# A change to a kernel

A Trainium2 kernel in raw Bass. Each change is traced through the code before it is run; then its result is given, and at the end why.

## The inputs

From the reference program:

~~~python
kernel_name = 'mk_early_fusion_embed_d1_tok_img256_r4_931b13'
~~~

The reference program's inputs, by name, type and shape:

~~~text
x: float32 [64, 1, 84, 84]
x_txt: int32 [64, 128]
L0_tok_weight: float32 [1600, 64]
L0_tok_bias: float32 [64]
L0_txt_leaf_ids: int32 [2048, 8]
L0_txt_op_ids: int32 [2048, 7]
L0_txt_comp_emb: float32 [256, 64]
L0_txt_op_emb: float32 [64, 64]
L0_txt_W_bin: float32 [192, 64]
L0_txt_b_bin: float32 [64]
L0_txt_gamma: float32 [64]
L0_txt_beta: float32 [64]
L0_attn_w_qkv: float32 [192, 64]
L0_attn_b_qkv: float32 [192]
L0_attn_w_proj: float32 [64, 64]
L0_attn_b_proj: float32 [64]
L0_attn_scale: float32 []
L0_attn_riem_scale: float32 []
L0_attn_grassman_scale: float32 []
L0_attn_bn_gamma: float32 [24]
L0_attn_bn_beta: float32 [24]
L0_attn_bn_mean: float32 [24]
L0_attn_bn_var: float32 [24]
L0_attn_conv_w: float32 [8, 24]
L0_attn_conv_b: float32 [8]
L0_ffn_Wr: float32 [64, 8]
L0_ffn_W1s: float32 [64, 256]
L0_ffn_b1s: float32 [256]
L0_ffn_W2s: float32 [256, 64]
L0_ffn_b2s: float32 [64]
L0_ffn_W1p: float32 [8, 64, 256]
L0_ffn_b1p: float32 [8, 256]
L0_ffn_W2p: float32 [8, 256, 64]
L0_ffn_b2p: float32 [8, 64]
~~~

## The kernel

This version passes the check below. Parts that the changes do not touch are left out, as marked.

~~~python
from contextlib import ExitStack
import concourse.bass as bass
from concourse import mybir
F32 = mybir.dt.float32
BF16 = mybir.dt.bfloat16
I32 = mybir.dt.int32
ACT = mybir.ActivationFunctionType
ALU = mybir.AluOpType
AX = mybir.AxisListType
P = 128
D = 64
B = 64
PAIRS = B // 2
TXT, TOK = 128, 5
N = TXT + TOK
NP = 136
H, HD = 8, 8
QB = HD
G = 2 * H
TILES = NP // 8
# ... lines 21 to 28 left out
EXPERTS, FF = 8, 256
# ... lines 30 to 33 left out
def need(eng, sem, value):
    if isinstance(value, int) and value <= 0:
        return
    eng.wait_ge(sem, value)
# ... lines 38 to 51 left out
    def step(self, ins):
        ins.then_inc(self.sem, 1)
        self.count += 1
        self.eng.wait_ge(self.sem, self.count)
def build(nc, a, out):
    ctx = ExitStack()
    with ctx:
        ctx.enter_context(nc.allow_non_contiguous_dma(reason="strided loads of weights and indices"))
        def sb(name, shape, dt=F32):
# ... lines 61 to 63 left out
        bank = [ctx.enter_context(nc.psum_tensor(f"bank{i}", [P, 512], F32)) for i in range(8)]
# ... lines 65 to 79 left out
        hn_t = sb("hn_t", [P, PAIRS, N])
        wn = sb("wn", [D, 4, 2, D])
        wq_dup = sb("wq_dup", [P, 2, P])
        wk_dup = sb("wk_dup", [P, 2, P])
# ... lines 84 to 90 left out
        b_qkv = sb("b_qkv", [P, 3])
# ... lines 92 to 94 left out
        w1_split = sb("w1_split", [P, 3, EXPERTS + 1, FF], BF16)
# ... lines 96 to 111 left out
        mix = sb("mix", [P, D])
        lin_a = sb("lin_a", [D, H])
        score_c = sb("score_c", [P, 2])
        bases = sb("bases", [P, PAIRS, 2, HD])
# ... lines 116 to 125 stand in the diff
                    n *= s
# ... lines 127 to 133 stand in the diff
                if len(shape) > 1:
                    v = v.rearrange(f"p ({' '.join(names)}) -> p {' '.join(names)}",
                                    **dict(zip(names, shape)))
                return v
            carve.used = at
            return carve
        one = carver()
# ... lines 141 to 172 left out
        one.at_txt = one.used[0]
# ... lines 174 to 184 left out
        hn_txt = one([B, D])
        hn_tok = one([PAIRS, D], F32, 2 * TOK)
        ln_sq = xs.rearrange("p a b -> p (a b)")[:, 0:B * D].rearrange("p (a b) -> p a b", a=B)
        st_txt = [one([2, D]) for _ in range(2)]
        st_tok = [one([2, D], F32, 2 * TOK) for _ in range(2)]
        hs = [one([NP]) for _ in range(2)]
        qkn = [one([2, P]) for _ in range(2)]
# ... lines 192 to 199 stand in the diff
        ym = qr([H, 3 * HD, HD])
        yt = qr([H * 3 * HD * (HD - 1)])
        qsd = qr([H])
        qri = qr([H])
        um = qr([H, HD, HD])
        sg = qr([H, HD])
        piv = qr([H])
# ... lines 207 to 217 stand in the diff
        vv = [two([NP]) for _ in range(2)]
# ... lines 219 to 226 stand in the diff
        mnx = two([G, 8])
        mnx5 = two([G, 8], F32, TOK)
# ... lines 229 to 245 stand in the diff
        rt_s = three([B, EXPERTS])
        rt_1 = three([B, EXPERTS])
        rt_x = three([B, EXPERTS])
        rt_16 = three([B, EXPERTS], BF16)
        wsp = three([B, 4, EXPERTS])
        wsp_tok = three([PAIRS, 4, EXPERTS], F32, 2 * TOK)
        st_w = [three([2, D]) for _ in range(2)]
        st_wk = [three([2, 4 * EXPERTS], F32, 2 * TOK) for _ in range(2)]
        mt = [three([2, N], BF16, D) for _ in range(2)]
        dup = three([2, P])
        x12 = [three([2 * N], BF16) for _ in range(2)]
        x13 = [three([2 * N], BF16) for _ in range(2)]
        x_r = three([2 * N])
        hg = [three([2, 2 * N]) for _ in range(HG)]
        yt_sb = three([N])
        yk = three([2, TOK])
        yo = [three([D]) for _ in range(3)]
        E = {}
        def ev(name):
            if name not in E:
                E[name] = sem(name)
            return E[name]
# ... lines 268 to 281 left out
        def weights(dve, ch):
# ... lines 283 to 285 left out
            nc.vector.tensor_copy(group_ones[:, :].rearrange("p (g k) -> p g k", g=G),
                                  group_of[:, :].unsqueeze(2).to_broadcast([P, G, 8]))
            dve.wait_ge(ev("w_turned"), 1)
            turned = [bank[5][:, i * D:i * D + D] for i in range(4)]
            for b in range(2):
                half, cols = slice(b * D, b * D + D), slice(b * D, b * D + D)
                for c in range(2):
                    nc.vector.tensor_copy(wq_dup[half, b, c * D:c * D + D], turned[0][half])
                    nc.vector.tensor_copy(wk_dup[half, b, c * D:c * D + D], turned[1][half])
# ... lines 295 to 297 left out
                nc.vector.tensor_copy(wqk_top[:, b, :], turned[b])
                nc.vector.tensor_copy(wr_pair[half, b, :], wr_both[half, :])
            nc.vector.tensor_copy(wp_both[:, :], turned[3])
            nc.vector.tensor_copy(conv_x[:, :].rearrange("c (b o k) -> c b o k", b=2, o=H),
# ... lines 302 to 312 stand in the diff
            nc.vector.tensor_tensor(b2_split[:, 2], b2_r, b2_split[:, 1], ALU.subtract)
            nc.vector.tensor_copy(sel_e[:, :, :], lane_of[0:D, :].unsqueeze(2).to_broadcast([D, EXPERTS, P]))
            dve.wait_ge(ev("bn_std"), 1)
            ch.step(nc.vector.reciprocal(bn_inv[:, 1:2], bn_inv[:, 0:1]))
            ch.step(nc.vector.tensor_tensor(bn_inv[:, 2:3], bn_inv[:, 1:2], bn[:, 0:1], ALU.mult))
            nc.vector.tensor_scalar(conv_a[:, :], conv_t[:, :], bn_inv[:, 2:3], score_scale[:, :], ALU.mult, ALU.mult)
            ch.step(nc.vector.tensor_tensor(bn_inv[:, 3:4], bn[:, 2:3], bn_inv[:, 2:3], ALU.mult))
            nc.vector.tensor_tensor(bn_inv[:, 3:4], bn[:, 1:2], bn_inv[:, 3:4], ALU.subtract).then_inc(ev("conv_ready"), 1)
# ... lines 321 to 323 left out
            nc.vector.tensor_tensor(mix[:, :].rearrange("p (o k) -> p o k", o=H),
                                    bank[6][:, 0:H].unsqueeze(2).to_broadcast([P, H, 8]),
                                    lane_of[:, :].unsqueeze(1).to_broadcast([P, H, 8]), ALU.mult)
            nc.vector.scalar_tensor_tensor(score_c[:, 1:2], lane_of[:, 7:8], MASKED, score_c[:, 0:1], ALU.mult,
                                           ALU.add).then_inc(ev("weights_ready"), 1)
        def factorise(dve):
            cs = ev("qr_chain")
            n = [0]
            def step(ins):
                ins.then_inc(cs, 1)
                n[0] += 1
                dve.wait_ge(cs, n[0])
            nc.vector.memset(ym[:, :, 2 * HD:3 * HD, :], 0.0).then_inc(cs, 1)
            n[0] += 1
            dve.wait_ge(cs, 1)
            nc.vector.memset(ym.rearrange("p h r c -> p h (r c)")[:, :, 2 * HD * HD::HD + 1], 1.0)
            dve.wait_ge(ev("qr_mm"), 1)
            nc.vector.tensor_copy(ym[:, :, 0:HD, :], bank[0][:, :].rearrange("p (c h r) -> p h r c", c=HD, h=H))
            last = nc.vector.tensor_tensor(
                ym[:, :, HD:2 * HD, :], bank[1][:, :].rearrange("p (t h c) -> p h t c", t=QB, h=H),
                b_top[:, :].rearrange("p (h c) -> p h c", h=H).unsqueeze(2).to_broadcast([P, H, QB, HD]), ALU.add)
            for c in range(QB):
                last.then_inc(ev("pivot"), 1)
# ... lines 347 to 362 stand in the diff
                rest = HD - 1 - c
                if not rest:
                    break
                step(nc.vector.scalar_tensor_tensor(piv, sg[:, :, c], 2.0, um[:, :, c, c], ALU.mult, ALU.add))
                step(nc.vector.reciprocal(pinv, piv))
                step(nc.vector.tensor_tensor(ucol[:, :, 0:rest], um[:, :, c + 1:, c],
                                             pinv.unsqueeze(2).to_broadcast([P, H, rest]), ALU.mult))
                tmp = yt[:, 0:H * rest * rest].rearrange("p (h r k) -> p h r k", h=H, r=rest)
                shape = [P, H, rest, rest]
                step(nc.vector.tensor_tensor(tmp, ucol[:, :, 0:rest].unsqueeze(3).to_broadcast(shape),
                                             um[:, :, c, c + 1:].unsqueeze(2).to_broadcast(shape), ALU.mult))
                step(nc.vector.tensor_tensor(um[:, :, c + 1:, c + 1:], um[:, :, c + 1:, c + 1:], tmp, ALU.subtract))
            step(nc.vector.tensor_scalar(sg, sg, -2.0, None, ALU.mult))
            for c in range(2):
                ins = nc.vector.tensor_tensor(mx[:, :, c].rearrange("p i h j -> p h i j"), ym[:, :, 2 * HD:, :],
                                              sg.unsqueeze(2).to_broadcast([P, H, HD, HD]), ALU.mult)
            ins.then_inc(ev("mx_done"), 1)
            dve.wait_ge(ev("bases_mm"), 1)
            for q in range(2):
                v = bank[2 + q][:, :].rearrange("p (i x b t) -> p b t x i", i=4, x=2, b=2)
# ... lines 383 to 388 stand in the diff
            prep = within(s + 1, 0, PAIRS)
            def scores(j):
                if not a:
# ... lines 392 to 394 left out
                masked = N - (8 - 1) * TILES
                parts = [[i for i in GROUPS[j] if i < masked], [i for i in GROUPS[j] if i >= masked]]
                for c, tiles in enumerate(parts):
                    if tiles:
                        lo, k = tiles[0] - GROUPS[j].start, len(tiles)
                        ins = nc.vector.tensor_scalar(
                            ll[u][:, tiles[0]:tiles[0] + k, :],
                            bank[2 + j % 2][:, lo * N:(lo + k) * N].rearrange("p (a b) -> p a b", a=k),
                            score_c[:, c:c + 1], None, ALU.add)
                ins.then_inc(ev("scores_out"), 1)
            if b1:
                need(dve, ev("t1_done"), s - 1)
                dve.wait_ge(ev("scores_out"), NG * s)
                nc.vector.tensor_reduce(mxv, ll[p1].rearrange("p t n -> p n t"), AX.X, ALU.max).then_inc(ev("mx_ready"), 1)
            if b2:
# ... lines 410 to 412 left out
                nc.vector.tensor_tensor(hp, hp, bank[7][:, 0:P].rearrange("p (a b) -> p a b", a=2), ALU.add)
                ht = h_tok[:, bass.ds(t, 1), :]
                nc.vector.tensor_tensor(ht, ht, bank[7][0:2 * TOK, P:P + D].unsqueeze(1), ALU.add).then_inc(ev("h_added"), 1)
            if b2:
# ... lines 417 to 419 left out
                for b in range(2):
                    nc.vector.bn_stats(st6[:, b, :], h_txt[:, bass.ds(2 * t + b, 1), :].rearrange("p a b -> p (a b)"))
                nc.vector.bn_stats(st6[0:2 * TOK, 2, :], h_tok[:, bass.ds(t, 1), :].rearrange("p a b -> p (a b)")).then_inc(
# ... lines 423 to 425 left out
                for b in range(2):
                    nc.vector.bn_aggr(mv[:, b, :], st6[:, b, :])
                nc.vector.bn_aggr(mv[0:2 * TOK, 2, :], st6[0:2 * TOK, 2, :]).then_inc(ev("moments"), 1)
# ... lines 429 to 441 stand in the diff
                dve.wait_ge(ev("rs_ready"), t + 1)
                need(dve, ev("t4a_done"), t)
                for b in range(2):
                    nc.vector.tensor_scalar(hn2[:, b, :], h_txt[:, bass.ds(2 * t + b, 1), :].rearrange("p a b -> p (a b)"),
                                            mv[:, b, 0:1], rs[:, b:b + 1], ALU.subtract, ALU.mult)
                for c in range(2):
                    ins = nc.vector.tensor_scalar(hn2k[:, c, :], h_tok[:, bass.ds(t, 1), :].rearrange("p a b -> p (a b)"),
                                                  mv[0:2 * TOK, 2, 0:1], rs[0:2 * TOK, 2:3], ALU.subtract, ALU.mult)
                ins.then_inc(ev("hn2_rows"), 1)
            if b1:
                dve.wait_ge(ev("t1_done"), s)
                nc.vector.tensor_reduce(mn, bank[7][:, 0:P].rearrange("p (g k) -> p g k", g=G), AX.X, ALU.max)
                nc.vector.tensor_reduce(mn5, bank[7][0:TOK, P:2 * P].rearrange("p (g k) -> p g k", g=G), AX.X,
                                        ALU.max).then_inc(ev("mn_done"), 1)
                dve.wait_ge(ev("mn_done"), s)
                nc.vector.tensor_copy(mnx, mn.unsqueeze(2).to_broadcast([P, G, 8]))
                nc.vector.tensor_copy(mnx5, mn5.unsqueeze(2).to_broadcast([TOK, G, 8])).then_inc(ev("mn_ready"), 1)
            scores(1)
            if b1:
                dve.wait_ge(ev("t2_done"), s)
                nc.vector.tensor_tensor(ll[p1], ll[p1], bank[7][:, 0:N].unsqueeze(1).to_broadcast([P, TILES, N]),
                                        ALU.subtract).then_inc(ev("sub_done"), 1)
# ... lines 464 to 483 left out
            if b1:
                dve.wait_ge(ev("exp_done"), s)
                need(dve, ev("av_done"), s - 1)
                nc.vector.tensor_reduce(es, ll[p1].rearrange("p t n -> p n t"), AX.X, ALU.add).then_inc(ev("es_ready"), 1)
# ... lines 488 to 498 left out
        def route(dve):
# ... lines 500 to 502 left out
            for i, (r, x) in enumerate(ROUTES()):
# ... lines 504 to 507 left out
                nc.vector.tensor_tensor(x, r, m.unsqueeze(2).to_broadcast(full), ALU.subtract).then_inc(ev("rt_shifted"), 1)
# ... lines 509 to 545 left out
        def combine(dve, s, u):
            t1, p1 = s + 1, 1 - u
# ... lines 548 to 555 left out
            for e in range(EXPERTS):
                if within(s, 0, PAIRS):
                    dve.wait_ge(ev("mask_mm"), EXPERTS * s + e + 1)
                    dve.wait_ge(ev("gelu_done"), CH * s + 2 * e + 2)
                    nc.vector.tensor_tensor(hg[e % HG], hg[e % HG],
                                            bank[4 + 2 * (e % 2)][:, 0:2 * N].unsqueeze(1).to_broadcast([P, 2, 2 * N]),
                                            ALU.mult).then_inc(ev("weighted"), 1)
                if e == 1 and within(s - 1, 0, PAIRS):
# ... lines 564 to 572 left out
                    nc.vector.tensor_tensor(yo[2][0:2 * TOK], yo[2][0:2 * TOK],
                                            h_tok[:, bass.ds(s - 1, 1), :].rearrange("p a d -> p (a d)"),
                                            ALU.add).then_inc(ev("y_out"), 1)
# ... lines 576 to 585 left out
                if e == 4 and within(t1, 0, PAIRS):
# ... lines 587 to 589 left out
                    nc.vector.tensor_copy(x12[p1], xd).then_inc(ev("x_piece"), 1)
                    dve.wait_ge(ev("x_piece"), 4 * t1 + 1)
                    nc.vector.tensor_copy(x13[p1][0:D], x12[p1][0:D])
                    nc.vector.tensor_tensor(x_r, xd, x12[p1], ALU.subtract).then_inc(ev("x_piece"), 1)
                    dve.wait_ge(ev("x_piece"), 4 * t1 + 2)
                if e == 5 and within(t1, 0, PAIRS):
                    nc.vector.tensor_copy(x12[p1][D:P], x_r[D:P]).then_inc(ev("x_piece"), 1)
                    dve.wait_ge(ev("x_piece"), 4 * t1 + 3)
                    nc.vector.tensor_tensor(x13[p1][D:P], x_r[D:P], x12[p1][D:P], ALU.subtract).then_inc(ev("x_piece"), 1)
# ... lines 599 to 601 left out
        def _(sp):
# ... lines 603 to 664 left out
            def diag(s, u):
                t, par = s + 1, 1 - u
                if within(t, 0, PAIRS):
                    sp.wait_ge(ev("k_copied"), t + 1)
                    if isinstance(t, int) and t < 2:
                        sp.wait_ge(ev("blocks_zero"), 2)
                    for g in range(G):
                        r = slice(8 * g, 8 * g + 8)
                        sp.dma_start(kbd[par][r, :, g, :], kk[par][r, :, :]).then_inc(ev("k_diag"), 16)
                    if isinstance(t, int) and t == 0:
                        sp.wait_ge(ev("v_copied"), 1)
                    else:
                        sp.wait_ge(ev("vt_done"), NVT * t)
                    for g in range(G):
                        r = slice(8 * g, 8 * g + 8)
                        sp.dma_start(vbt[r, g, :], vv[par][r, :]).then_inc(ev("v_diag"), 16)
# ... lines 681 to 691 left out
        def _(pool):
# ... lines 693 to 720 left out
            def affine(level, s):
                shape = [P, 8 >> level, D]
# ... lines 723 to 728 left out
                nc.gpsimd.tensor_tensor(lv_g[level], lv_h[level], gamma_bc.unsqueeze(1).to_broadcast(shape),
                                        ALU.mult).then_inc(ev(f"gained{level}"), 1)
                pool.wait_ge(ev(f"gained{level}"), s + 1)
                nc.gpsimd.tensor_tensor(lv_g[level], lv_g[level], beta_bc.unsqueeze(1).to_broadcast(shape),
                                        ALU.add).then_inc(ev(f"leveled{level}" if level < 2 else "roots_raw" if first else "roots_ready"), 1)
            def tree(s, _):
# ... lines 735 to 738 left out
                if within(s - 2, 0, TS):
                    affine(2, s - 2)
                    if isinstance(s, int) and s == 2:
# ... lines 742 to 744 left out
            slots(pool, 0, 3, TS, TS + 2, 1, tree)
            pool.wait_ge(ev("roots_stored"), 16 * TS)
            for b in range(B):
                nc.gpsimd.indirect_dma_start(
# ... lines 749 to 760 stand in the diff
                    need(pool, ev("p_mm"), t - 1)
                    shape = [P, 2, H, HD]
                    for b in range(2):
                        nc.gpsimd.tensor_tensor(
                            mqx[par][:, b], bases[:, bass.ds(t, 1), 0, :].unsqueeze(2).to_broadcast(shape),
                            group_of[:, b * H:b * H + H].unsqueeze(1).unsqueeze(3).to_broadcast(shape), ALU.mult)
                    nc.gpsimd.tensor_tensor(mkx[par], bases[:, bass.ds(t, 1), 1, :].to_broadcast([P, H, HD]),
                                            head_of[:, :].unsqueeze(2).to_broadcast([P, H, HD]),
                                            ALU.mult).then_inc(ev("mq_ready"), 1)
# ... lines 770 to 772 left out
                if within(t, 0, PAIRS):
                    pool.wait_ge(ev("k_copied"), t + 1)
                    need(pool, ev("lg_done"), NG * (t - 1))
                    shape = [D, 2, H, NP]
                    nc.gpsimd.tensor_tensor(linb[par][0:D], kk[par][0:D].unsqueeze(2).to_broadcast(shape),
                                            lin_a[:, :].unsqueeze(1).unsqueeze(3).to_broadcast(shape),
                                            ALU.mult).then_inc(ev("lin_ready"), 1)
            slots(pool, -1, 5, PAIRS - 1, PAIRS + 2, 2, attention)
        @block.scalar
        def _(act):
# ... lines 783 to 831 left out
            act.wait_ge(ev("weights_loaded"), 16 * WLOADS)
# ... lines 833 to 840 left out
            def first(s, u):
# ... lines 842 to 846 left out
                if within(s - 1, 0, PAIRS):
                    act.wait_ge(ev("hs_ready"), s)
                    nc.scalar.activation(hn_t[:, bass.ds(s - 1, 1), :], hs[1 - u][:, 0:N].unsqueeze(1),
                                         ACT.Identity).then_inc(ev("hn_t_ready"), 1)
# ... lines 851 to 855 left out
            for c in range(QB):
                act.wait_ge(ev("pivot"), c + 1)
                nc.scalar.activation(qsd, ym[:, :, c, c], ACT.Sqrt).then_inc(ev("pivot_root"), 1)
            def attention(s, u):
                t1, p1 = s + 1, 1 - u
# ... lines 861 to 865 left out
                def turned(r):
                    act.wait_ge(ev("vt_done"), NVT * s + r + 1)
                    need(act, ev("av_done"), s - 1)
                    n = len(VTS[r])
                    nc.scalar.activation(vbd[u][:, VTS[r].start:VTS[r].stop, :],
                                         bank[5 + r % 2][:, 0:n * P].rearrange("p (a b) -> p a b", a=n),
                                         ACT.Identity).then_inc(ev("vt_copied"), 1)
                for j in range(NG):
# ... lines 874 to 876 left out
                    if within(t1, 0, PAIRS):
                        if j == 0:
                            act.wait_ge(ev("q_mm"), t1 + 1)
                            need(act, ev("lg_done"), NG * (t1 - 1))
                            nc.scalar.activation(qq[p1].rearrange("p a b -> p (a b)"), bank[6][:, 0:2 * N], ACT.Identity,
                                                 bias=b_qkv[:, 0:1]).then_inc(ev("q_copied"), 1)
                        if j == 1:
                            act.wait_ge(ev("v_mm"), t1 + 1)
                            need(act, ev("v_diag"), 16 * G * (t1 - 1))
                            nc.scalar.activation(vv[p1][:, 0:N], bank[6][:, 0:N], ACT.Identity,
                                                 bias=b_qkv[:, 2:3]).then_inc(ev("v_copied"), 1)
# ... lines 888 to 891 left out
                        if j == 2:
                            act.wait_ge(ev("q2_mm"), t1 + 1)
                            nc.scalar.activation(qq[p1][D:P].rearrange("p a b -> p (a b)"), bank[6][D:P, 0:2 * N],
                                                 ACT.Identity).then_inc(ev("q2_ready"), 1)
# ... lines 896 to 898 left out
                    if j == 4 and within(s - 1, 0, PAIRS):
                        act.wait_ge(ev("sub_done"), s)
                        nc.scalar.activation(ll[p1], ll[p1], ACT.Exp).then_inc(ev("exp_done"), 1)
# ... lines 902 to 904 left out
                    if j == 5 and within(s, 0, PAIRS):
                        turned(4)
                if within(s - 2, 0, PAIRS):
# ... lines 908 to 914 stand in the diff
                nc.scalar.activation(x, x, ACT.Exp).then_inc(ev("rt_exp"), 1)
            def experts(s, u):
                t1, p1 = s + 1, 1 - u
                for c in range(CH):
# ... lines 919 to 924 left out
                    if c == 1 and within(t1, 0, PAIRS):
                        need(act, ev("w_turned2"), t1 - 1)
                        if isinstance(t1, int) and t1 == 0:
                            act.wait_ge(ev("weights_split"), 1)
                        nc.scalar.activation(st_w[p1], wsp[:, bass.ds(2 * t1, 2)].rearrange(
# ... lines 930 to 935 left out
        def _(dve):
# ... lines 937 to 955 left out
            nc.vector.tensor_tensor(comp, comp, comp_st[:, 0, :].unsqueeze(2).to_broadcast([P, 2, D]),
                                    ALU.subtract).then_inc(ev("comp_centred"), 1)
            dve.wait_ge(ev("comp_sq"), 1)
            nc.vector.tensor_reduce(comp_st[:, 1, :], comp_sq, AX.X, ALU.add).then_inc(ev("comp_var"), 1)
# ... lines 960 to 986 left out
            def pick_ids(s, u):
                if not isinstance(s, int) or 2 * s + u > 0:
                    dve.wait_ge(ev("ids_bc"), 2 * s + u)
                nc.vector.tensor_scalar(ids_one, ids_all, ident[0:ST, bass.ds(2 * s + u, 1)], None,
                                        ALU.mult).then_inc(ev("ids_picked"), 1)
# ... lines 992 to 1004 left out
            def variance(level, s):
                dve.wait_ge(ev(f"sq{level}"), s + 1)
                need(dve, ev(f"std{level}"), s)
                nc.vector.tensor_reduce(lv_var[level], lv_sq[level], AX.X, ALU.add).then_inc(ev(f"var{level}"), 1)
            def norm(level, s):
                shape = [P, 8 >> level, D]
# ... lines 1011 to 1014 left out
                nc.vector.tensor_tensor(lv_h[level], LV[level], lv_inv[level].unsqueeze(2).to_broadcast(shape),
                                        ALU.mult).then_inc(ev(f"normed{level}"), 1)
# ... lines 1017 to 1044 left out
            ins.then_inc(ev("tok_ready"), 1)
            dve.wait_ge(ev("tok_ready"), 1)
            weights(dve, ch)
            def norm1(g):
                w = ln_slice(g)
                if g:
                    dve.wait_ge(ev(f"gathered{g - 1}"), 256)
                ch.step(nc.vector.tensor_reduce(w["s"], w["h"], AX.X, ALU.add))
                ch.step(nc.vector.tensor_scalar(w["m"], w["s"], 1.0 / D, None, ALU.mult))
                nc.vector.tensor_tensor(w["hn"], w["h"], w["m"].unsqueeze(2).to_broadcast(w["shape"]),
                                        ALU.subtract).then_inc(ev("ln_centred"), 1)
                dve.wait_ge(ev("ln_sq"), g + 1)
                nc.vector.tensor_reduce(w["v"], w["sq"], AX.X, ALU.add).then_inc(ev("ln_var"), 1)
                dve.wait_ge(ev("ln_std"), g + 1)
                ch.step(nc.vector.reciprocal(w["r"], w["d"]))
                nc.vector.tensor_tensor(w["hn"], w["hn"], w["r"].unsqueeze(2).to_broadcast(w["shape"]),
                                        ALU.mult).then_inc(ev("hn_ready"), 1)
            def first(s, u):
                p1 = 1 - u
# ... lines 1064 to 1072 left out
                if within(s - 1, 0, PAIRS):
# ... lines 1074 to 1077 left out
                    nc.vector.tensor_tensor(qkt[p1], bank[4 + p1][0:TOK, 0:2 * P].rearrange("p (a b) -> p a b", a=2),
                                            b_qk_rows[0:TOK, :].unsqueeze(1).to_broadcast([TOK, 2, P]),
                                            ALU.add).then_inc(ev("qk_ready"), 1)
                if within(s - 2, 0, PAIRS):
                    dve.wait_ge(ev("gram_mm"), s - 1)
                    shape = [P, 2, G, HD]
                    nc.vector.tensor_tensor(gm[u], bank[6 + u][:, 0:2 * P].rearrange("p (a g b) -> p a g b", a=2, g=G),
                                            group_of[:, :].unsqueeze(1).unsqueeze(3).to_broadcast(shape),
                                            ALU.mult).then_inc(ev("gm_ready"), 1)
                    dve.wait_ge(ev("gm_ready"), s - 1)
                    for x in range(2):
                        half = slice(x * D, x * D + D)
                        ins = nc.vector.tensor_reduce(
                            gall[half, :, x, :, bass.ds(s - 2, 1)].rearrange("p a b c -> p b (a c)"),
                            gm[u][half].rearrange("p a g b -> p a b g"), AX.X, ALU.add)
# ... lines 1093 to 1099 left out
            dve.wait_ge(ev("hn_t_ready"), PAIRS)
            for x in range(2):
                for b in range(2):
                    half = slice(b * D, b * D + D)
                    nc.vector.tensor_copy(top[half, x, 0:TOK, x, b, :], hn_t[half, :, TXT:N].rearrange("p t n -> p n t"))
# ... lines 1105 to 1120 stand in the diff
        @block.tensor
        def _(pe):
            mm = nc.tensor.matmul
            pe.wait_ge(ev("ident_ready"), 1)
# ... lines 1125 to 1129 left out
            for side in range(2):
                half = slice(side * D, side * D + D)
# ... lines 1132 to 1160 left out
            def turn(level, s, dst):
# ... lines 1162 to 1164 left out
                else:
                    pe.wait_ge(ev("kids0_copied"), min(s + 2, TS) if isinstance(s, int) else s + 2)
# ... lines 1167 to 1206 left out
            for b in range(2):
                for c in range(steps):
                    last = c == steps - 1
# ... lines 1210 to 1219 left out
            pe.wait_ge(ev("weights_loaded"), 16 * WLOADS)
# ... lines 1221 to 1229 left out
            def first(s, u):
                p1 = 1 - u
# ... lines 1232 to 1237 left out
                if within(s - 1, 0, PAIRS):
# ... lines 1239 to 1241 left out
                    mm(bank[2 + p1][:, 0:2 * P], hs[p1][:, 0:TXT], w, start=True, stop=True)
                    mm(bank[4 + p1][0:TOK, 0:2 * P], hs[p1][:, TXT:N], w, start=True, stop=True).then_inc(ev("qk_mm"), 1)
                if within(s - 2, 0, PAIRS):
                    pe.wait_ge(ev("qk_ready"), s - 1)
                    need(pe, ev("gm_ready"), s - 3)
                    for b in range(2):
                        o = bank[6 + u][:, b * P:b * P + P]
                        mm(o, qkn[u][:, b, :], qkn[u][:, b, :], start=True, stop=False)
# ... lines 1250 to 1256 stand in the diff
                   start=True, stop=True)
            for r in range(QB):
                for x in range(2):
                    ins = mm(bank[1][:, r * D:r * D + D], top[:, x, r].rearrange("p a b c -> p (a b c)"),
# ... lines 1261 to 1263 left out
            for i in range(HD):
# ... lines 1265 to 1268 left out
            def attention(s, u):
                t1, p1 = s + 1, 1 - u
                prep = within(t1, 0, PAIRS)
                a, b1, b2 = within(s, 0, PAIRS), within(s - 1, 0, PAIRS), within(s - 2, 0, PAIRS)
                def dots(j):
                    if j == 0:
                        pe.wait_ge(ev("k_diag"), 16 * G * (s + 1))
                        pe.wait_ge(ev("q2_ready"), s + 1)
# ... lines 1277 to 1283 left out
                def mixed(j):
                    pe.wait_ge(ev("sq_done"), 2 * NG * s + 2 * j + 2)
                    need(pe, ev("scores_out"), NG * s + j - 1)
                    if j == 0:
                        pe.wait_ge(ev("lin_ready"), s + 1)
                    for i, tile in enumerate(GROUPS[j]):
# ... lines 1290 to 1293 left out
                        for b in range(2):
                            keys = linb[u][:, b].rearrange("p o m -> p (o m)")
                            ins = mm(bank[2 + j % 2][b * D:b * D + D, cols],
                                     keys[:, tile:tile + TILES * (D - 1) + 1:TILES], qq[u][:, b, :],
                                     start=False, stop=True)
                    ins.then_inc(ev("lg_done"), 1)
                def turn_values(r):
                    if r == 0:
                        pe.wait_ge(ev("v_diag"), 16 * G * (s + 1))
                    if r == 1 and prep:
                        pe.wait_ge(ev("q2_ready"), t1 + 1)
                    need(pe, ev("vt_copied"), NVT * s + r - 1)
                    flat = vbt.rearrange("p g m -> p (g m)")
                    for i, tile in enumerate(VTS[r]):
                        ins = pe.transpose(bank[5 + r % 2][:, i * P:i * P + P], flat[:, tile:tile + TILES * (P - 1) + 1:TILES],
                                           ident[:, :])
                    ins.then_inc(ev("vt_done"), 1)
                for j in range(NG):
                    if a:
# ... lines 1313 to 1329 stand in the diff
                        mm(bank[7][:, 0:P], ot[:, 0:TXT], wp_pair[:, :], start=True, stop=False)
                        mm(bank[7][:, 0:P], ones_row[:, :], bp_row[:, :, :].rearrange("p a b -> p (a b)"), start=False, stop=True)
                        mm(bank[7][0:2 * TOK, P:P + D], ot5.rearrange("p a b -> p (a b)"), wp_both[:, :], start=True, stop=False)
                        mm(bank[7][0:2 * TOK, P:P + D], ones_row[:, 0:2 * TOK], bp_row[:, 0, :], start=False,
                           stop=True).then_inc(ev("pr_done"), 1)
                    if j == 1 and prep:
                        pe.wait_ge(ev("q_copied"), t1 + 1)
                        mm(bank[6][:, 0:N], wv_pair[:, :], hn_t[:, bass.ds(t1, 1), :].rearrange("p a b -> p (a b)"),
                           start=True, stop=True).then_inc(ev("v_mm"), 1)
                        pe.wait_ge(ev("k_copied"), t1 + 1)
                        pe.wait_ge(ev("mq_ready"), t1 + 1)
                        for b in range(2):
                            ins = mm(bank[5][:, b * D:b * D + D], mqx[p1][:, b].rearrange("p a b c -> p (a b c)"),
                                     mkx[p1].rearrange("p a b -> p (a b)"), start=True, stop=True)
# ... lines 1344 to 1361 left out
                    if j == 3 and b2:
                        pe.wait_ge(ev("hn2_rows"), s - 1)
                        pe.wait_ge(ev("sub_done"), min(s, PAIRS) if isinstance(s, int) else s)
# ... lines 1365 to 1381 left out
                if b1:
                    pe.wait_ge(ev("exp_done"), s)
                    need(pe, ev("ot_ready"), s - 1)
                    for tile in range(TILES):
                        mm(bank[4][:, 0:N], vbd[p1][:, tile, :], ll[p1][:, tile, :], start=tile == 0,
                           stop=tile == TILES - 1)
                    pe.wait_ge(ev("es_ready"), s)
                    mm(bank[4][:, N:2 * N], group_ones[:, :], es, start=True, stop=True).then_inc(ev("av_done"), 1)
                if a:
                    mixed(NG - 1)
            slots(pe, -1, 5, PAIRS - 1, PAIRS + 2, 2, attention)
# ... lines 1393 to 1398 stand in the diff
                    if c == 0:
                        pe.wait_ge(ev("x_piece"), 4 * s + 4)
                    need(pe, ev("gelu_done"), CH * s + c - 2)
                    for k, x in enumerate((x12, x12, x13)):
                        ins = mm(bank[c % 3][:, 0:2 * N], w1_split[:, k, c // 2, (c % 2) * P:(c % 2) * P + P],
# ... lines 1404 to 1428 left out
                for e in range(EXPERTS + 3):
# ... lines 1430 to 1435 left out
                    if e == 0 and within(s - 1, 0, PAIRS):
                        pe.wait_ge(ev("y_copied"), s)
                        pe.wait_ge(ev("mt_ready"), min(s + 1, PAIRS) if isinstance(s, int) else s + 1)
# ... lines 1439 to 1455 left out
WLOADS = 2 * 11 + 1 + 2 * 4 + 8 + 1 + 4 + 3 + 1
NVT = -(-TILES // 4)
# ... lines 1458 to 1484 left out
~~~

## The check

Each version is built for the chip and then run in the instruction-level simulator with its race detector on. The run must end, and the outputs must be finite and agree with the reference within bounds. A version can fail by a data race, a semaphore race, a deadlock, NaN or inf, wrong values, a read of memory that it has not written, or a refusal by the build. The simulator fills memory that was never written with NaN and refuses most reads of bytes that still belong to an earlier tile.

## Change 1, to the kernel above

~~~diff
--- before.py
+++ after.py
@@ -116,10 +116,10 @@
         router = sb("router", [P, B, EXPERTS])
         router_tok = sb("router_tok", [2 * TOK, PAIRS, EXPERTS])
         countdown = sb("countdown", [P, EXPERTS])
-        ARENA = 31500
+        ARENA = 32700
         arena = sb("arena", [P, ARENA])
-        def carver():
-            at = [0]
+        def carver(start=0, end=ARENA):
+            at = [start]
             def carve(shape, dt=F32, parts=P):
                 n = 1
                 for s in shape:
@@ -127,7 +127,7 @@
                 words = n if dt != BF16 else (n + 1) // 2
                 v = arena[0:parts, at[0]:at[0] + words]
                 at[0] += words
-                assert at[0] <= ARENA, at[0]
+                assert at[0] <= end, at[0]
                 if dt != F32:
                     v = v.bitcast(dt)
                 names = "abcde"[:len(shape)]
@@ -192,8 +192,7 @@
         qkt = [one([2, P], F32, TOK) for _ in range(2)]
         gm = [one([2, G, HD]) for _ in range(2)]
         b2_r = one([D], F32, D)
-        w1_f = hn_txt.rearrange("p a b -> p (a b)")[:, 0:(EXPERTS + 1) * FF].rearrange("p (e f) -> p e f", f=FF)
-        w1_r = carver()([EXPERTS + 1, FF])
+        w1_f = one([EXPERTS + 1, FF])
         qr = carver()
         gall = qr([HD, 2, 2, PAIRS])
         top = qr([2, HD, 2, 2, PAIRS])
@@ -207,11 +206,9 @@
         pinv = qr([H])
         ucol = qr([H, HD])
         mx = qr([HD, 2, H, HD])
-        assert qr.used[0] < one.at_txt
-        two = carver()
-        kbd = [two([2, G, NP]) for _ in range(2)]
-        vbt = two([G, NP])
-        vbd = [two([TILES, P]) for _ in range(2)]
+        QR_END, TREE_END = qr.used[0], one.at_txt
+        w1_r = carver(QR_END, TREE_END)([EXPERTS + 1, FF])
+        two = carver(QR_END, TREE_END)
         linb = [two([2, H, NP]) for _ in range(2)]
         qq = [two([2, N]) for _ in range(2)]
         kk = [two([2, NP]) for _ in range(2)]
@@ -219,8 +216,16 @@
         pm = [two([2, D]) for _ in range(2)]
         mqx = [two([2, 2, H, HD]) for _ in range(2)]
         mkx = [two([H, HD]) for _ in range(2)]
+        tk10 = [two([2, TOK]) for _ in range(2)]
+        ot5 = two([2, TOK])
+        mv = two([3, 2])
+        two = carver(TREE_END)
+        kbd = [two([2, G, NP]) for _ in range(2)]
+        vbt = two([G, NP])
+        vbd = [two([TILES, P]) for _ in range(2)]
+        two = carver(0, QR_END)
+        ll = [two([TILES, N]) for _ in range(2)]
         sq = [[two([3 * N]) for _ in range(2)] for _ in range(2)]
-        ll = [two([TILES, N]) for _ in range(2)]
         mxv = two([N])
         mn = two([G])
         mn5 = two([G], F32, TOK)
@@ -229,17 +234,13 @@
         es = two([N])
         rec = two([N])
         ot = two([N])
-        ot5 = two([2, TOK])
         gate = two([2])
         st6 = two([3, 6])
-        mv = two([3, 2])
         ve = two([3])
         rs = two([3])
         hn2 = two([2, D])
         hn2k = two([2, D], F32, 2 * TOK)
         hs2 = [two([N]) for _ in range(2)]
-        tk10 = [two([2, TOK]) for _ in range(2)]
-        print('one',one.used,'txt',one.at_txt,'qr',qr.used,'two',two.used)
         three = carver()
         rt_m = three([B])
         rt_w = three([B, EXPERTS])
@@ -302,11 +303,6 @@
                                   conv_t[:, :].unsqueeze(1).unsqueeze(3).to_broadcast([3 * H, 2, H, 8]))
             nc.vector.tensor_copy(cb_x[:, :].rearrange("c (b o k) -> c b o k", b=2, o=H),
                                   cb_row[:, :].unsqueeze(1).unsqueeze(3).to_broadcast([1, 2, H, 8]))
-            ch.step(nc.vector.tensor_copy(w1_split[:, 0], w1_f))
-            ch.step(nc.vector.tensor_tensor(w1_r, w1_f, w1_split[:, 0], ALU.subtract))
-            ch.step(nc.vector.tensor_copy(w1_split[:, 1], w1_r))
-            nc.vector.tensor_tensor(w1_split[0:D, 2], w1_r[0:D], w1_split[0:D, 1], ALU.subtract)
-            nc.vector.tensor_copy(w1_split[D:P, 2], w1_split[D:P, 0])
             ch.step(nc.vector.tensor_copy(b2_split[:, 0], b2_rows[:, :]))
             ch.step(nc.vector.tensor_tensor(b2_r, b2_rows[:, :], b2_split[:, 0], ALU.subtract))
             ch.step(nc.vector.tensor_copy(b2_split[:, 1], b2_r))
@@ -347,16 +343,18 @@
                 dve.wait_ge(ev("pivot"), c + 1)
                 dve.wait_ge(ev("pivot_root"), c + 1)
                 step(nc.vector.reciprocal(qri, qsd))
-                step(nc.vector.tensor_tensor(ym[:, :, :, c], ym[:, :, :, c],
-                                             qri.unsqueeze(2).to_broadcast([P, H, 3 * HD]), ALU.mult))
+                n_rows = 2 * HD + 1
+                live = slice(c, c + n_rows)
+                step(nc.vector.tensor_tensor(ym[:, :, live, c], ym[:, :, live, c],
+                                             qri.unsqueeze(2).to_broadcast([P, H, n_rows]), ALU.mult))
                 rest = HD - 1 - c
                 if not rest:
                     break
-                tmp = yt[:, 0:H * 3 * HD * rest].rearrange("p (h r k) -> p h r k", h=H, r=3 * HD)
-                shape = [P, H, 3 * HD, rest]
-                step(nc.vector.tensor_tensor(tmp, ym[:, :, :, c].unsqueeze(3).to_broadcast(shape),
+                tmp = yt[:, 0:H * n_rows * rest].rearrange("p (h r k) -> p h r k", h=H, r=n_rows)
+                shape = [P, H, n_rows, rest]
+                step(nc.vector.tensor_tensor(tmp, ym[:, :, live, c].unsqueeze(3).to_broadcast(shape),
                                              ym[:, :, c + 1:HD, c].unsqueeze(2).to_broadcast(shape), ALU.mult))
-                last = nc.vector.tensor_tensor(ym[:, :, :, c + 1:], ym[:, :, :, c + 1:], tmp, ALU.subtract)
+                last = nc.vector.tensor_tensor(ym[:, :, live, c + 1:], ym[:, :, live, c + 1:], tmp, ALU.subtract)
             step(nc.vector.tensor_copy(um, ym[:, :, HD:2 * HD, :]))
             for c in range(QB):
                 step(nc.vector.tensor_scalar(sg[:, :, c], um[:, :, c, c], 0.0, 0.5, ALU.is_ge, ALU.subtract))
@@ -383,6 +381,12 @@
                 for b in range(2):
                     half = slice(b * D, b * D + D)
                     nc.vector.tensor_copy(bases[half, :, :, 4 * q:4 * q + 4], v[half, b]).then_inc(ev("bases_ready"), 1)
+        def copy_keys(dve, t, par):
+            dve.wait_ge(ev("k_mm"), t + 1)
+            need(dve, ev("k_diag"), 16 * G * (t - 1))
+            need(dve, ev("lin_ready"), t - 1)
+            nc.vector.tensor_scalar(kk[par][:, :, 0:N], bank[5][:, 0:2 * N].rearrange("p (a b) -> p a b", a=2),
+                                    b_qkv[:, 1:2], None, ALU.add).then_inc(ev("k_copied"), 1)
         def attention_dve(dve, s, u):
             p1 = 1 - u
             a, b1, b2 = within(s, 0, PAIRS), within(s - 1, 0, PAIRS), within(s - 2, 0, PAIRS)
@@ -429,13 +433,8 @@
                 dve.wait_ge(ev("moments"), t + 1)
                 need(dve, ev("rs_ready"), t)
                 nc.vector.tensor_scalar(ve, mv[:, :, 1], EPS, None, ALU.add).then_inc(ev("ve_ready"), 1)
-            if prep:
-                t = s + 1
-                dve.wait_ge(ev("k_mm"), t + 1)
-                need(dve, ev("k_diag"), 16 * G * (t - 1))
-                need(dve, ev("lin_ready"), t - 1)
-                nc.vector.tensor_scalar(kk[p1][:, :, 0:N], bank[5][:, 0:2 * N].rearrange("p (a b) -> p a b", a=2),
-                                        b_qkv[:, 1:2], None, ALU.add).then_inc(ev("k_copied"), 1)
+            if prep and not (isinstance(s, int) and s == -1):
+                copy_keys(dve, s + 1, p1)
             scores(0)
             if b2:
                 t = s - 2
@@ -749,12 +748,22 @@
                     out=h_txt[:, b, :], out_offset=None, in_=root_dram,
                     in_offset=bass.IndirectOffsetOnAxis(ap=txt_idx[:, b:b + 1], axis=0)).then_inc(
                         ev(f"gathered{b // 16}"), 16)
+            pool.wait_ge(ev("weights_loaded"), 16 * WLOADS)
+            pool.wait_ge(ev("tok_ready"), 1)
+            ch.step(nc.gpsimd.tensor_copy(w1_split[:, 0], w1_f))
+            ch.step(nc.gpsimd.tensor_tensor(w1_r, w1_f, w1_split[:, 0], ALU.subtract))
+            ch.step(nc.gpsimd.tensor_copy(w1_split[:, 1], w1_r))
+            ch.step(nc.gpsimd.tensor_tensor(w1_split[:, 2], w1_r, w1_split[:, 1], ALU.subtract))
+            nc.gpsimd.tensor_copy(w1_split[D:P, 2], w1_split[D:P, 0]).then_inc(ev("w1_pieces"), 1)
+            for v in (*linb, *kk, *vv, *tk10, *qq, *pm, ot5):
+                nc.gpsimd.memset(v, 0.0)
+            nc.gpsimd.memset(mv, 1.0).then_inc(ev("rows_zero"), 1)
+            pool.wait_ge(ev("rows_zero"), 1)
+            pool.wait_ge(ev("top_ready"), 1)
+            nc.gpsimd.memset(vbt, 0.0)
+            for par in (1, 0):
+                nc.gpsimd.memset(kbd[par], 0.0).then_inc(ev("blocks_zero"), 1)
             pool.wait_ge(ev("bases_ready"), 4)
-            for par in range(2):
-                nc.gpsimd.memset(kbd[par], 0.0)
-            nc.gpsimd.memset(mv, 1.0)
-            nc.gpsimd.memset(ot5, 0.0).then_inc(ev("blocks_zero"), 1)
-            pool.wait_ge(ev("blocks_zero"), 2)
             def attention(s, u):
                 t, par = s + 1, 1 - u
                 if within(t, 0, PAIRS):
@@ -908,7 +917,8 @@
                     act.wait_ge(ev("hs2_ready"), s - 1)
                     nc.scalar.activation(hn_t[:, bass.ds(s - 2, 1), :], hs2[u].unsqueeze(1),
                                          ACT.Identity).then_inc(ev("hn2_ready"), 1)
-            act.wait_ge(ev("blocks_zero"), 2)
+            act.wait_ge(ev("rows_zero"), 1)
+            act.wait_ge(ev("top_ready"), 1)
             slots(act, -1, 5, PAIRS - 1, PAIRS + 2, 2, attention)
             for i, (r, x) in enumerate(ROUTES()):
                 act.wait_ge(ev("rt_shifted"), i + 1)
@@ -1105,16 +1115,9 @@
                     ins = nc.vector.tensor_copy(top[half, x, TOK:QB, x, b, :],
                                                 hn_t[half, :, 0:QB - TOK].rearrange("p t n -> p n t"))
             ins.then_inc(ev("top_ready"), 1)
+            dve.wait_ge(ev("rows_zero"), 1)
+            copy_keys(dve, 0, 0)
             factorise(dve)
-            for par in range(2):
-                nc.vector.memset(linb[par], 0.0)
-                nc.vector.memset(kk[par], 0.0)
-                nc.vector.memset(vv[par], 0.0)
-                nc.vector.memset(tk10[par], 0.0)
-                nc.vector.memset(qq[par], 0.0)
-                nc.vector.memset(pm[par], 0.0)
-            nc.vector.memset(vbt, 0.0).then_inc(ev("blocks_zero"), 1)
-            dve.wait_ge(ev("blocks_zero"), 2)
             slots(dve, -1, 5, PAIRS - 1, PAIRS + 2, 2, lambda s, u: attention_dve(dve, s, u))
             route(dve)
             slots(dve, -1, 3, PAIRS - 1, PAIRS + 1, 2, lambda s, u: combine(dve, s, u))
@@ -1250,7 +1253,17 @@
                         ins = mm(o, qkt[u][:, b, :], qkt[u][:, b, :], start=False, stop=True)
                     ins.then_inc(ev("gram_mm"), 1)
             slots(pe, 0, 5, PAIRS - 1, PAIRS + 2, 2, first)
+            def queries_keys(s, t1):
+                need(pe, ev("q2_ready"), t1)
+                need(pe, ev("vt_copied"), NVT * s)
+                for o, w, done in ((bank[6], wq_dup, "q_mm"), (bank[5], wk_dup, "k_mm")):
+                    for b in range(2):
+                        ins = mm(o[:, b * N:b * N + N], w[:, b, :],
+                                 hn_t[:, bass.ds(t1, 1), :].rearrange("p a b -> p (a b)"), start=True, stop=True)
+                    ins.then_inc(ev(done), 1)
             pe.wait_ge(ev("gall_ready"), PAIRS)
+            pe.wait_ge(ev("hn_t_ready"), 1)
+            queries_keys(-1, 0)
             pe.wait_ge(ev("top_ready"), 1)
             for c in range(HD):
                 mm(bank[0][:, c * D:c * D + D], gall[:, c].rearrange("p a b c -> p (a b c)"), ident2[:, :],
@@ -1313,17 +1326,8 @@
                         dots(j)
                         if j:
                             mixed(j - 1)
-                    if j == 0 and prep:
-                        need(pe, ev("q2_ready"), t1)
-                        need(pe, ev("vt_copied"), NVT * s)
-                        for b in range(2):
-                            ins = mm(bank[6][:, b * N:b * N + N], wq_dup[:, b, :],
-                                     hn_t[:, bass.ds(t1, 1), :].rearrange("p a b -> p (a b)"), start=True, stop=True)
-                        ins.then_inc(ev("q_mm"), 1)
-                        for b in range(2):
-                            ins = mm(bank[5][:, b * N:b * N + N], wk_dup[:, b, :],
-                                     hn_t[:, bass.ds(t1, 1), :].rearrange("p a b -> p (a b)"), start=True, stop=True)
-                        ins.then_inc(ev("k_mm"), 1)
+                    if j == 0 and prep and not (isinstance(s, int) and s == -1):
+                        queries_keys(s, t1)
                     if j == 0 and b2:
                         pe.wait_ge(ev("ot_ready"), s - 1)
                         need(pe, ev("router_out"), s - 2)
@@ -1393,6 +1397,7 @@
             pe.wait_ge(ev("hn2_ready"), PAIRS)
             pe.wait_ge(ev("router_out"), PAIRS)
             pe.wait_ge(ev("weights_split"), 1)
+            pe.wait_ge(ev("w1_pieces"), 1)
             def experts(s, u):
                 t1, p1 = s + 1, 1 - u
                 def up(c):
~~~

### Trace

1. Hunks, in order.
- Carver: `ARENA` 31500 to 32700 words per partition; `carver(start, end)` with assert `at[0] <= end`.
- `w1_f` leaves its alias on `hn_txt`; `w1_r`, `linb`, `qq`, `kk`, `vv`, `pm`, `mqx`, `mkx`, `tk10`, `ot5`, `mv` go to [QR_END, TREE_END); `kbd`, `vbt`, `vbd` go from TREE_END; `ll`, `sq` and the rest go to [0, QR_END).
- DVE `weights`: the w1 split is removed.
- `factorise`: rows narrowed to `live`.
- `copy_keys` split out; the t=0 call precedes `factorise`.
- Pool: w1 split, memsets, `w1_pieces`, `rows_zero`, `blocks_zero`.
- ACT waits on `rows_zero` and `top_ready`.
- DVE memsets removed.
- PE: `queries_keys(-1, 0)` moved up on banks 5 and 6; wait on `w1_pieces`.

2. Space. qr: gall 1024, top 2048, ym 1536, yt 1344, qsd+qri 16, um 512, sg 64, piv+pinv 16, ucol 64, mx 1024. QR_END = 7648.
Middle region: linb 4352, qq 532, kk 544, vv 272, pm 256, mqx 512, mkx 128, tk10 20, ot5 10, mv 6 = 6632, ending at 14280. w1_r (2304) ends at 9952.
Upper region: kbd 8704, vbt 2176, vbd 4352 = 15232, so TREE_END must lie between 14280 and 17468. TREE_END comes from lines 141 to 172, left out. The total SBUF sum also cannot be formed; the arena grows by 4800 bytes.
Low region: ll 4522, sq 1596, mxv 133, mn+mn5 32, mnx+mnx5 256, es+rec+ot 399, gate 2, st6 18, ve+rs 6, hn2+hn2k 256, hs2 266 = 7486, below 7648. Closed.

3. Do the narrowed rows keep the factorisation? `live = slice(c, c + 17)`. c=0: rows 0..16. c=3: rows 3..19. c=7: rows 7..23. Rows 0..7 hold the Gram block; column c needs only rows c..7. Rows 8..15 hold the top block, always live. Rows 16..23 hold the identity; row 16+r is zero in columns below r, and stays so because its factor is zero, so only rows up to 16+c matter. The multiplier `ym[:, :, c + 1:HD, c]` lies inside live rows. Skipped rows r<c are never read afterwards: `um` takes rows 8..15, `mx` takes 16.., ACT reads `ym[:, :, c, c]`, last written while c was live. Values match.

4. Are the operands legal? `[P, H, 17, rest]` no longer merges h with r, giving three free dims. The retained `um[:, :, c + 1:, c + 1:]` subtraction already has three unmergeable free dims on the same instruction. tmp needs at most 8·17·7 = 952 words of 1344. The `pivot` and `step` waits stand between every write and read. Closed.

5. Pool w1 split. `w1_f` is DMA-loaded and awaited by `pool.wait_ge(ev("weights_loaded"), 16 * WLOADS)`. All operands are in SBUF, legal for GpSimd. The chain: split 0, w1_r, split 1, split 2 on all partitions, then `[D:P, 2]` from split 0. The Trainium skill's GPSIMD page warns that consecutive Pool instructions are no barrier between Q7 cores; each `ch.step` waits. The final copy stays within the same partitions. Split 2 ends as before: residual on 0..63, split 0 above. PE reads it only after `w1_pieces` 1. Whether `ch` exists in the Pool block rests on lines 693 to 720, left out.

6. Does w1_r, or the memset of 7648..14280, hit a live tree buffer? Pool has passed `roots_stored` at 16·TS, so the tree is finished, and `tok_ready`, so DVE's token work is too. One later reader is `ln_sq`, a view of `xs`, written and read during `norm1`, which can overlap Pool's work. If the first 4096 words of `xs` reach into 7648..14280, this is a race. The placement of `xs` is left out; printed lines neither place it there nor exclude it. `txt_idx`, read by the gathers, is likewise unplaced.

7. Pool memsets of the middle region against w1_r: w1_r's last read is the stepped split 2 subtract, so `linb` may be cleared after it. Next `rows_zero` 1.
First writers: DVE `copy_keys` waits `rows_zero`; ACT waits `rows_zero` before `qq` and `vv`; `ot5`, `tk10` and `mv` writers on DVE or ACT follow the same waits; Pool itself waits before `linb`. PE readers follow those producers.

8. Upper region. `vbt` and `kbd` are cleared after `top_ready`. Old residents include hn_txt, hn_tok, st_*, hs, qkn, qkt, gm. DVE posts `top_ready` after `hn_t_ready` PAIRS and after consuming every `gram_mm`, so ACT's hs reads, PE's qkn and qkt reads and DVE's gm reads precede it. `b2_r` was finished in `weights`. `w1_f` is Pool's own, stepped. `vbd` is written by ACT behind its `top_ready` wait.

9. `blocks_zero`: formerly one from DVE and one from Pool; now `for par in (1, 0)` gives two from Pool. SP waits 2 for t=0 and t=1, so both kbd halves and the earlier vbt memset are done before the DMAs. No other increments remain in the diff. Closed.

10. Early q/k matmuls. Banks 6 and 5 last held gram and qk results. `gall_ready` PAIRS follows DVE's reads of banks 6, 7 and, earlier in its queue, of 4, 5. `hn_t_ready` 1 covers pair 0. Both `need` values are at or below 0 (0 and -NVT). `q_mm` and `k_mm` become 1. `factorise` uses banks 0..3, leaving 5 and 6 intact until ACT copies q and DVE copies k. At s=-1 PE skips the pair, then at j=1 waits `q_copied` 1 and `k_copied` 1. At s=0, `queries_keys(0, 1)` raises the counts to 2. At the last prep, s=30, t1=31, they reach 32.

11. Deadlock? PE posts `k_mm` without needing `rows_zero`. Pool reaches `rows_zero` from loads and `tok_ready`, which precede. DVE posts `top_ready` before waiting on either. Pool needs `top_ready` only afterward. Then `factorise` waits on `qr_mm`, posted by PE after `top_ready`. ACT serves `pivot` before its new waits, both already due. No cycle.
`copy_keys(dve, 0, 0)`: -1 maps to par 0, as in t=0 readers; the skipped call at s=-1 keeps `k_copied` at t+1.

12. Low region aliasing. `sq` (4522..6118) meets ym and yt. Its producers follow `dots`, which PE issues only after the bases matmuls that need `mx_done`, so ym and yt are spent. `ll[0]` covers gall and top, read by PE before `qr_mm`. `hn2`, `hn2k`, `hs2` cover mx, read before `bases_mm`. In order completion on PE carries these.

13. `three` at 0.. now lies on ll and sq. For the last pair, PE's value matmuls over ll precede `pr_done`, which DVE's h addition needs before leaving attention, ahead of `route`. hs2 (7220..7486) meets hg, written after ACT's last `hn2_ready`. linb and qq under hg are spent by then. Closed as far as printed.

14. Weighing. The row narrowing, semaphore counts and printed aliases close. The riskiest new access is Pool's write over 7648..14280 beside `norm1`, guarded by `roots_stored` and `tok_ready`; the `xs` placement stays open, as do TREE_END and the Pool `ch`. Nothing printed leads to a failure, so the forecast is a pass, with a race on `ln_sq` as the main alternative.

Verdict before the run: it passes the check (chance of passing: 77 in 100).

### Result

The version failed with a data race.

~~~text
RaceCondition: Serialization hazard (Pool instruction with Q7 core 4 reading SBUF partitions 64-79 then Pool instruction with Q7 core 0 reading SBUF partitions 64-79): the earlier instruction completes at semaphore $127 >= 256 and engine Pool has only waited for $127 >= 0 when the current instruction issues; two Q7 cores both reading, or both writing, the same 16 SBUF partitions at the same time can corrupt data and hang the Pool engine (seen on trn2 hardware). Make the Pool engine wait for the earlier instruction's completion before it issues the current one.
Earlier instruction:
I-658 :  PL DMACopy out=[dt.float32@h_txt_set+960:[[4096, 128], [1, 64]]] in=[dt.float32@root_table_set:[[64, 2048], [1, 64]], dt.int32@arena_set+14757:[[32700, 128], [1, 1]], R[Pool_last_index_656]] queue=qPoolDynamic mode=Copy oob_is_err=True cce_op=AluOpType.bypass single_packet=False ant_dge_precooked=False  update:S[gathered0]+=16
Current instruction:
I-813 :  PL TensorCopy wait:S[pool_chain]>=6 out=[dt.bfloat16@w1_split_set+446976:[[6912, 64], [1, 2304]]] in=[dt.bfloat16@w1_split_set+442368:[[6912, 64], [1, 2304]]]  update:S[w1_pieces]++1
~~~

## Trying a fix

A Pool compute instruction counts its Q7 cores from the operand's start partition. In I-813, `nc.gpsimd.tensor_copy(w1_split[D:P, 2], w1_split[D:P, 0])`, core 0 therefore reads partitions 64-79. The earlier I-658 is a text gather at `h_txt` offset 960, b = 15; there core 4 reads those partitions. It completes at `gathered0` >= 256, and Pool has waited only for `pool_chain` >= 6, which covers no gather. The change moved this copy from DVE to Pool. A bare wait for the gathers would leave the same slip behind the copy: the unawaited memsets of `linb` and the rest write 64-79 with core 4. The repair here keeps core numbering consistent on Pool. DVE can make this one copy after `rows_zero`, curing both sides. The other printed Pool operands start at partition 0.

~~~diff
--- before.py
+++ after.py
@@ -755,5 +755,4 @@
             ch.step(nc.gpsimd.tensor_copy(w1_split[:, 1], w1_r))
             ch.step(nc.gpsimd.tensor_tensor(w1_split[:, 2], w1_r, w1_split[:, 1], ALU.subtract))
-            nc.gpsimd.tensor_copy(w1_split[D:P, 2], w1_split[D:P, 0]).then_inc(ev("w1_pieces"), 1)
             for v in (*linb, *kk, *vv, *tk10, *qq, *pm, ot5):
                 nc.gpsimd.memset(v, 0.0)
@@ -1118,4 +1117,5 @@
             dve.wait_ge(ev("rows_zero"), 1)
             copy_keys(dve, 0, 0)
+            nc.vector.tensor_copy(w1_split[D:P, 2], w1_split[D:P, 0]).then_inc(ev("w1_pieces"), 1)
             factorise(dve)
             slots(dve, -1, 5, PAIRS - 1, PAIRS + 2, 2, lambda s, u: attention_dve(dve, s, u))
~~~

Pool awaits all three split pieces through `ch.step` before it posts `rows_zero`, and DVE waits for that before the copy. PE still waits for `w1_pieces` 1, now posted by DVE, which carries Pool's writes with it. No wait is added, and PE waits for `w1_pieces` only after its attention work, so no cycle arises, and space is unchanged. The remaining risk is a second fault hidden behind the first, such as `ln_sq` in `xs` against the cleared middle region or a late alias. A pass is more likely. Chance of passing: 77 in 100.

The patched version passed the check.

The run confirms that I-813 was the reported fault and that DVE may make the copy; it was not run on a chip. The patch cures the fault, because no printed Pool operand now starts at partition 64. It gives up one part of the change: this copy is back on DVE, ahead of `factorise`. ACT, after its `rows_zero` wait, could take it instead. No run tested the predicted clash with the memsets alone. Pool had also waited for `roots_stored`, `weights_loaded` and `tok_ready`, not only for `pool_chain`; none of the three counts the gathers.

## Why change 1 failed

The rule that decides the case comes from the message: two Q7 cores may not both read, or both write, the same 16 partitions at once. The Trainium skill's GPSIMD page adds that Pool program order is no barrier between cores. Before the change this copy ran on DVE, and Pool's printed work after the gathers began at partition 0. A chip is exposed too: the clash can corrupt data or hang Pool.

The trace in hindsight. Step 5 went wrong. It cited the warning about Q7 cores, then closed with "The final copy stays within the same partitions." It assumed that equal partitions mean equal cores. Asking what Pool still had in flight, and from which partition each neighbour starts, would have shown the gathers before the copy and the memsets after it.

Step 6 looked at the gathers only as readers of `txt_idx` bytes. The message places that buffer at words 14742 to 14805 (14757 minus 15), clear of 7648..14280. Its `ln_sq` suspicion is untouched by the repair, and the patched version passed with no race reported there. Step 5's open `ch` resolves: the message shows `pool_chain` at 6.

Step 12 said that `hn2`, `hn2k` and `hs2` cover `mx`. `mx` is 6624..7648, and `hn2` (6964..7092), `hn2k` (7092..7220) and `hs2` (7220..7486) lie inside it. It also said that `ll[0]` covers `gall` and `top`. `ll[0]` is 0..2261 and `top` is 1024..3072, so the rest of `top` lies under `ll[1]` (2261..4522), which also covers the first part of `ym`. Step 13 put `qq` under `hg` without support: by the printed sizes `hg` starts at 7144 with 532 words per buffer and `qq` begins at 12000 and ends at 12532, so `hg` would reach it only with `HG` at 10 or more, and the value of `HG` is not printed.

To carry over. When a Pool compute instruction is added or moved, map its Q7 cores from the start partition of each operand. Wherever it and another Pool instruction both read, or both write, the same 16 partitions with different cores, Pool must wait for the earlier one's completion before it issues the later one. The earlier one need not be the one just before: an indirect DMA still in flight counts too.
